# Attention with linear position bias, then a block-quantized gated feed-forward layer

A Trainium2 kernel in raw Bass, and a series of changes to it. Each change is traced through the code, then its result is given.

`plan()` gives every side job a unit number in `AT`, and each engine walks 272 units in that order, with 256 of them carrying attention scores and softmax for four batches. The array fills PSUM banks in two rings: `ST` is mostly emptied by ScalarE through `st_free`, and `MX` by VectorE through `mx_free`. Sixteen feed-forward pairs run between the scores: GpSimd and VectorE scale and round blocks of 16, and the array transposes and multiplies the results. Residual sums stay in `x_s`. SP stages the split query and key rows through DRAM, writes the row maxima back into `q_op`, and stores finished groups from two `o_s` buffers, all ordered by counting semaphores.

## The inputs

The reference program's inputs, by name, type and shape:

~~~text
L0_attn_inputs: float32 [4, 1024, 128]
L0_attn_Wq: float32 [128, 128]
L0_attn_bq: float32 [128]
L0_attn_Wk: float32 [128, 128]
L0_attn_bk: float32 [128]
L0_attn_Wv: float32 [128, 128]
L0_attn_bv: float32 [128]
L0_attn_Wo: float32 [128, 128]
L0_attn_bo: float32 [128]
L0_ffn_w_gate: float32 [352, 128]
L0_ffn_w_up: float32 [352, 128]
L0_ffn_w_down: float32 [128, 352]
~~~

## The kernel

This version passes the check below. Parts that the changes do not touch are left out, as marked.

~~~python
from contextlib import ExitStack
import concourse.bass as bass
from concourse import mybir
F32 = mybir.dt.float32
BF16 = mybir.dt.bfloat16
I32 = mybir.dt.int32
ALU = mybir.AluOpType
ACT = mybir.ActivationFunctionType
AX = mybir.AxisListType
P = 128
B, S, E = 4, 1024, 128
H = 16
D = E // H
I = 352
NT = B * S // P
GT = 4
NG = B * S // (GT * P)
GW = GT * P
QUADS = H // 4
KT = S // P
HALF = S // 2
UNITS = 2 * KT
NU = B * QUADS * UNITS
BLK = 16
IC = [(0, 128), (128, 128), (256, I - 256)]
LN_EPS = 1e-5
LN_TILES = [slice(0, KT), slice(KT, NT)]
SCALE = float(D) ** -0.5
SLOPES = [2.0 ** (-8.0 * (h + 1) / H) for h in range(H)]
ROUND = 1.5 * 2.0 ** 22
EXP_BITS = 0x7F800000
TWO_ONES = 1 + (0x3F80 / 2 ** 23)
Q_PART = [0, 0, 0, 1, 1, 2]
K_PART = [0, 1, 2, 0, 1, 0]
C = len(Q_PART)
HROWS = D * C
ROW_BIAS = HROWS
ROW_MAX = ROW_BIAS + 3
ROW_END = ROW_MAX + 2
XROWS = P // 2
assert len(K_PART) == C and ROW_END <= XROWS
W_GATE, W_UP, W_DOWN = 0, 3 * P, 6 * P
W_END = 6 * P + I
PW = 2 * P
JOB_0 = W_END + 2 * PW
PI = 2 * I
NP = NT // 2
QKV_IN = 16 * 6
W_IN = 16 * 7
X_LOADS = 4
PARTS_IN = 16 * 6
GATHERED = 16 * 4
BIAS_IN = 16 * 2
MAX_IN = 16 * 2
LEAD = 22
CHUNKS = 2 * B * QUADS * UNITS
HALVES = 2 * B * QUADS
FFN_FIRST, FFN_STEP = 6, 15
AT_END = ("turn", "pvT")
IN_DVE_RING = ("pvT", "bvo")
def turn_unit(m):
    return (16 * m + 15 - LEAD) // 2 + 1
def chunk(pos):
    m, c = divmod(pos, 16)
    n, half = divmod(m, 2)
    x, g, qt = c % 2, c // 8, c // 2 % 4
    return m, n // QUADS, n % QUADS, half, x, g, qt
def unit_of(U):
    n, u = divmod(U, UNITS)
    return n // QUADS, n % QUADS, u // KT, u % KT
HEAD = tuple((x, g) for x in ((LEAD + 1) % 2, LEAD % 2) for g in range(2))
LAST = (CHUNKS - LEAD) // 2
RINGED = LAST + 1
TAIL_BANKS = 5
def head(U, j):
    return HEAD[j] if U < LAST else HEAD[2 * (j % 2) + j // 2]
FROM_XT = {("gate", 0): 2, ("gate", 1): 4, ("up", 0): 7, ("up", 1): 9, ("hT", 0): 23, ("hT", 1): 26,
           ("down", 0): 28, ("down", 1): 31}
ROUNDED = 13
def norm_unit(b):
    return 1 if b == 1 else 60 * b - 59
def parts_unit(g):
    return 60 * (g // 2 - 1) + 16 + 15 * (g % 2)
def plan():
    at, busy = {}, set()
    def put(first, *job):
        place = job[0] in AT_END
        while (first, place) in busy:
            first += 1
        busy.add((first, place))
        at[job] = first
        return first
    for U, job in enumerate(("bvo", "gT", "uT", "dT")):
        put(U, job)
    for m in range(HALVES):
        if m >= LEAD // 16:
            put(turn_unit(m), "turn", m)
        put(KT * (m + 1) + (2 if m + 1 < HALVES else 1), "pvT", m)
    for p in range(NP):
        start = FFN_FIRST + FFN_STEP * p
        U = put(start, "xT", p)
        for kind, t in FROM_XT:
            U = U + (ROUNDED if (kind, t) == ("hT", 0) else 1)
            if p + 1 < NP or kind in ("gate", "up"):
                U = max(U, start + FROM_XT[kind, t])
            U = put(U, kind, p, t)
    for b in range(1, B):
        for g in (2 * b, 2 * b + 1):
            U = norm_unit(b) + 1 + 4 * (g % 2)
            for name in ("xnT", "q", "k"):
                U = put(U + 1, name, g)
            assert U < parts_unit(g)
            put(max(U, QUADS * UNITS * (b - 1) + 2) + 1, "v", g)
    U = 0
    for hb in range(2 * B):
        U = put(max(U, at["pvT", hb // 2 * 8 + 6 + hb % 2], at["down", 2 * hb + 1, 1] - 1) + 1, "ctxT", hb)
        for i in range(2):
            U = put(max(U, at["down", 2 * hb + 1, 1]) + 1 + i, "wo", hb, i)
    return at
AT = plan()
JOBS = {}
for _job, _unit in AT.items():
    JOBS.setdefault(_unit, []).append(_job)
def middle(U):
    return [job for job in JOBS.get(U, ()) if job[0] not in AT_END]
def end(U):
    return [job for job in JOBS.get(U, ()) if job[0] in AT_END]
def rings():
    act, dve = {}, {}
    def to_act(*key):
        act[key] = len(act)
    def to_dve(*key):
        dve[key] = len(dve)
    for g in range(2):
        for name in ("xnT", "q", "k", "v"):
            to_act(name, g)
    for pos in range(LEAD):
        to_dve("max", pos)
        if pos == 17:
            to_act("turn", 0)
    def to_ring(job):
        (to_dve if job[0] in IN_DVE_RING else to_act)(*job)
    for U in range(NU + 2 * KT):
        for i in range(2):
            if LEAD + 2 * U + i < CHUNKS:
                to_dve("max", LEAD + 2 * U + i)
            for j in (2 * i, 2 * i + 1):
                if U < NU:
                    to_act("exp", U, j)
            for job in middle(U) if i == 0 else ():
                to_ring(job)
        for job in end(U):
            to_ring(job)
    return act, dve
ST, MX = rings()
def attn_ffn(nc, x, wq, bq, wk, bk, wv, bv, wo, bo, wg, wu, wd, out):
    with ExitStack() as ctx:
        def sb(name, shape, dt):
            return ctx.enter_context(nc.sbuf_tensor(name, shape, dt))
        def psum(name, shape, dt):
            return ctx.enter_context(nc.psum_tensor(name, shape, dt))
        def sem(name):
            return ctx.enter_context(nc.semaphore(name))
# ... lines 164 to 191 left out
        q_rows = nc.dram_tensor("q_rows", [P, C, B * S], BF16, kind="Internal").ap()
        k_rows = nc.dram_tensor("k_rows", [P, C, B * S], BF16, kind="Internal").ap()
        bias_rows = nc.dram_tensor("bias_rows", [H, 3, S], BF16, kind="Internal").ap()
        m_rows = [nc.dram_tensor(f"m_rows{i}", [2, 2, 2, 4, P], BF16, kind="Internal").ap() for i in range(2)]
# ... lines 196 to 245 left out
        m_in = [sem(f"m_in{i}") for i in range(2)]
        st_full = sem("st_full")
        st_free = sem("st_free")
        mx_full = sem("mx_full")
        mx_free = sem("mx_free")
        pv_done = sem("pv_done")
        pv_kept = sem("pv_kept")
        bv_ok = sem("bv_ok")
        bo_ok = sem("bo_ok")
        xb_ok = sem("xb_ok")
        max_abs_ok = sem("max_abs_ok")
        inv_ok = sem("inv_ok")
        hid_ok = sem("hid_ok")
        down_ok = sem("down_ok")
        out_ok = sem("out_ok")
        last_out_ok = sem("last_out_ok")
        z_ok = sem("z_ok")
        pow_ok = sem("pow_ok")
        quant_ok = sem("quant_ok")
        stored = [sem(f"stored{i}") for i in range(2)]
        x_tok = x.rearrange("b (t p) e -> (b t) p e", p=P)
        out_tok = out.rearrange("b (t p) e -> (b t) p e", p=P)
        block = ctx.enter_context(nc.Block())
        def blocks(ap):
            return ap.rearrange("p (n k) -> p n k", k=BLK)
        def spread(ap):
            return ap.unsqueeze(2).to_broadcast([ap.shape[0], ap.shape[1], BLK])
        tail = ST["exp", RINGED, 0]
        pvT_slot = MX["pvT", HALVES - 2] % 2
        def bank(*key):
            n = ST[key]
            if n >= tail and (n - tail) % TAIL_BANKS < 2:
                return mx[1 - pvT_slot][:, 512 * ((n - tail) % TAIL_BANKS):][:, 0:512]
            i = (n if n < tail else tail + (n - tail) % TAIL_BANKS - 2) % 3
            return low[:, 512 * i:512 * i + 512]
        def slot(*key):
            return mx[pvT_slot if key == ("pvT", HALVES - 1) else MX[key] % 2]
        def pair_x(p):
            return xn_s[p // 4 % 2][:, p % 4 * PW:(p % 4 + 1) * PW]
        def head_rows(x, end):
            return slice(XROWS * x, XROWS * x + end)
        def job_cols(job):
            return JOB_0 if job == 0 else PI + (PW if job + 1 < NP else 0)
        def x_cols(job):
            first = W_END if job == 0 else PI
            return [(first + i * PW, p) for i, p in enumerate((0, 1) if job == 0 else (job + 1,)) if p < NP]
        @block.sync
        def _(sp):
            for i in range(2):
                sp.sem_inc(stored[i], 16)
            q_flat = q_rows.rearrange("r c s -> (r c) s")
            k_flat = k_rows.rearrange("r c s -> (r c) s")
            def x_load(g):
                sp.dma_start(x_s[:, g * GW:(g + 1) * GW].rearrange("p (t e) -> p t e", e=E),
                             x_tok[g * GT:(g + 1) * GT].rearrange("t p e -> p t e")).then_inc(
                                 x_in[g * X_LOADS // NG], 16)
            for g in range(2):
                x_load(g)
            for dst, src in ((wq_s, wq), (wk_s, wk), (wv_s, wv)):
                sp.dma_start(dst[:], src).then_inc(qkv_in, 16)
            for dst, src in ((bq_s, bq), (bk_s, bk), (bv_s, bv)):
                sp.dma_start(dst[:], src.rearrange("(p a) -> p a", a=1)).then_inc(qkv_in, 16)
            for g in range(2, NG):
                x_load(g)
            for base, w in ((W_GATE, wg), (W_UP, wu)):
# ... lines 311 to 313 left out
            sp.dma_start(w_all[:, W_DOWN:W_DOWN + I], wd).then_inc(w_in, 16)
            sp.dma_start(wo_s[:], wo).then_inc(w_in, 16)
            sp.dma_start(bo_s[:], bo.rearrange("(a e) -> a e", a=1).to_broadcast([P, E])).then_inc(w_in, 16)
            def part_rows(part):
                return slice(*((0, 3), (3, 5), (5, 6))[part])
            def q_part(g, part):
                to = q_rows[:, part_rows(part), g * GW:(g + 1) * GW]
                sp.dma_start(to, qk_p[g % 2][0][:, part:part + 1, :].to_broadcast([P, to.shape[1], GW])).then_inc(
                    parts_out[g % 2], 16)
            def k_parts(g, part):
                to = k_rows[:, part_rows(part), g * GW:(g + 1) * GW]
                sp.dma_start(to, qk_p[g % 2][1][:, 0:to.shape[1], :]).then_inc(parts_out[g % 2], 16)
            def parts_to_dram(g):
                sp.wait_ge(two_parts_ok, g + 1)
                q_part(g, 0)
                q_part(g, 1)
                k_parts(g, 1)
                k_parts(g, 2)
                sp.wait_ge(parts_ok, g + 1)
                q_part(g, 2)
                k_parts(g, 0)
            def gather(b, quad):
                r0, col = 32 * quad * C, b * S
                if b:
                    sp.wait_ge(st_free, ST["exp", ((b - 1) * QUADS + quad + 1) * UNITS - 1, 3] + 1)
                for i in range(2):
                    sp.wait_ge(parts_out[i], (b + 1) * PARTS_IN)
                for to, rows in ((q_op, q_flat), (k_op, k_flat)):
                    for x in range(2):
                        sp.dma_start(to[quad][XROWS * x:XROWS * x + HROWS, :, :],
                                     rows[r0:r0 + 4 * HROWS, col:col + S].rearrange(
                                         "(g x r) s -> x r g s", g=2, x=2)[x]).then_inc(gathered[quad], 16)
            def bias_rows_in(quad):
                for x in range(2):
                    sp.dma_start(k_op[quad][XROWS * x + ROW_BIAS:XROWS * x + ROW_MAX, :, :],
                                 bias_rows[4 * quad:4 * quad + 4].rearrange("(g x) c s -> x c g s", x=2)[x]).then_inc(
                                     bias_in[quad], 16)
            def max_rows(m):
                i, quad, half = m % 2, m // 2 % QUADS, m % 2
                sp.wait_ge(st_free, ST["turn", m] + 1)
                if m >= 2:
                    sp.wait_ge(m_in[i], m // 2 * MAX_IN)
                sp.dma_start(m_rows[i].rearrange("c x g t q -> (c x g t) q"), max_t[i][:]).then_inc(m_out[i], 16)
                sp.wait_ge(m_out[i], (m // 2 + 1) * 16)
                for part in range(2):
                    sp.dma_start(q_op[quad][ROW_MAX + part:P:XROWS, :, half * HALF:(half + 1) * HALF],
                                 m_rows[i][part].rearrange("x g t q -> x g (t q)")).then_inc(m_in[i], 16)
            def store(g, t0, t1):
                i = g % 2
                if g + 1 < NG:
                    sp.wait_ge(out_ok, 2 * g + t1 * 2 // GT)
                else:
                    sp.wait_ge(last_out_ok, t1 * 2 // GT)
                sp.dma_start(out_tok[g * GT + t0:g * GT + t1].rearrange("t p e -> p t e"),
                             o_s[i][:, t0 * P:t1 * P].rearrange("p (t e) -> p t e", e=E)).then_inc(stored[i], 16)
            sp.wait_ge(bias_ok, 1)
            sp.dma_start(bias_rows, bias_p).then_inc(bias_out, 16)
            sp.wait_ge(ones_ok, 1)
            sp.wait_ge(bias_out, 16)
            for quad in range(QUADS):
                bias_rows_in(quad)
            for g in range(2):
                parts_to_dram(g)
            for quad in range(QUADS):
                gather(0, quad)
            max_rows(0)
            for U in range(NU + 2 * KT):
                for job in JOBS.get(U - 1, ()):
                    if job[0] == "turn":
                        max_rows(job[1])
                for g in range(2, NG):
                    if parts_unit(g) + 6 == U:
                        parts_to_dram(g)
                for b in range(1, B):
                    for quad in range(QUADS):
                        if max(parts_unit(2 * b + 1) + 7, (b - 1) * QUADS * UNITS + (quad + 1) * UNITS + 1) == U:
                            gather(b, quad)
                for job in JOBS.get(U - 3, ()):
                    if job[0] == "wo" and job[2] == 1:
                        if job[1] + 1 < NG:
                            store(job[1], 0, GT)
            for t in (0, GT // 2):
                store(NG - 1, t, t + GT // 2)
            for i in range(2):
                sp.wait_ge(stored[i], 16 + 16 * NG // 2 + 16 * i)
        @block.gpsimd
        def _(pool):
            steps = [0]
            def mark(ins):
                steps[0] += 1
                ins.then_inc(pool_step, 1)
            def settle():
                pool.wait_ge(pool_step, steps[0])
            def link(ins):
                mark(ins)
                settle()
            link(nc.gpsimd.memset(ident[:], 0.0))
            nc.gpsimd.affine_select(out=ident[:], in_=ident[:], compare_op=ALU.not_equal, fill=1.0, base=0,
                                    pattern=[[-1, P]], channel_multiplier=1).then_inc(ident_ok, 1)
            link(nc.gpsimd.memset(slope[:], 0.0))
# ... lines 414 to 425 left out
            def last_parts(g):
                i = g % 2
                pool.wait_ge(two_parts_ok, g + 1)
                nc.gpsimd.tensor_tensor(qk_p[i][0][:, 2, :], qk_r[i][0], qk_p[i][0][:, 1, :], ALU.subtract)
                nc.gpsimd.tensor_tensor(qk_p[i][1][:, 2, :], qk_r[i][1], qk_p[i][1][:, 1, :],
                                        ALU.subtract).then_inc(parts_ok, 1)
# ... lines 432 to 435 left out
            pool.wait_ge(ident_ok, 1)
            nc.gpsimd.tensor_scalar(bv_w[:], ident[:], 0.0, bv_s[:, 0:1], ALU.mult, ALU.add).then_inc(bv_ok, 1)
            def scale_to_grid(job):
                pool.wait_ge(inv_ok, job + 1)
                w, values = (W_END, w_all) if job == 0 else (PI, hid)
                mark(nc.gpsimd.tensor_tensor(blocks(zb[:, 0:w]), blocks(values[:]), spread(inv[:, 0:w // BLK]), ALU.mult))
                for c, p in x_cols(job):
                    mark(nc.gpsimd.tensor_tensor(blocks(zb[:, c:c + PW]), blocks(pair_x(p)),
                                                 spread(inv[:, c // BLK:(c + PW) // BLK]), ALU.mult))
                settle()
                pool.sem_inc(z_ok, 1)
            def add_power(job):
                w = job_cols(job)
                z, m = zb[:, 0:w], mb[:, 0:w]
                pool.wait_ge(pow_ok, job + 1)
                link(nc.gpsimd.tensor_scalar(m, m, 1.0, ROUND, ALU.max, ALU.mult))
                link(nc.gpsimd.tensor_tensor(z, z, m, ALU.add))
            def take_power(job):
                w = job_cols(job)
                z, m = zb[:, 0:w], mb[:, 0:w]
                link(nc.gpsimd.tensor_tensor(z, z, m, ALU.subtract))
            def scale_back(job):
                if job == 0:
                    mark(nc.gpsimd.tensor_tensor(blocks(w_all[:]), blocks(zb[:, 0:W_END]), spread(sc[:, 0:W_END // BLK]),
                                                 ALU.mult))
                else:
                    n = PI // BLK
                    if job >= 2:
                        pool.wait_ge(st_full, ST["hT", job - 2, 1] + 1)
                    mark(nc.gpsimd.tensor_tensor(
                        hq[:, :, 0:I].rearrange("p t (n k) -> p t n k", k=BLK),
                        zb[:, 0:PI].rearrange("p (t n k) -> p t n k", t=2, k=BLK),
                        sc[:, 0:n].rearrange("p (t n) -> p t n", t=2).unsqueeze(3).to_broadcast([P, 2, n // 2, BLK]),
                        ALU.mult))
                for c, p in x_cols(job):
                    if p >= 2:
                        pool.wait_ge(st_full, ST["xT", p - 2] + 1)
                    mark(nc.gpsimd.tensor_tensor(blocks(xq[p % 2][:]), blocks(zb[:, c:c + PW]),
                                                 spread(sc[:, c // BLK:(c + PW) // BLK]), ALU.mult))
                settle()
                pool.sem_inc(quant_ok, 1)
            def add_bias(b):
                pool.wait_ge(bo_ok, 1)
                for i in range(2):
                    group = x_s[:, b * S + i * GW:b * S + (i + 1) * GW].rearrange("p (t e) -> p t e", e=E)
                    ins = nc.gpsimd.tensor_tensor(group, group, bo_s[:].unsqueeze(1).to_broadcast([P, GT, E]), ALU.add)
                ins.then_inc(xb_ok, 1)
            def normalize(g):
                b, i = g // 2, g % 2
                pool.wait_ge(ln_ok, 2)
                for t in range(GT):
                    c = (i * GT + t) * P
                    ins = nc.gpsimd.tensor_scalar(xn_s[b % 2][:, c:c + P], x_s[:, b * S + c:b * S + c + P],
                                                  rstd[:, g * GT + t:g * GT + t + 1], nmr[:, g * GT + t:g * GT + t + 1],
                                                  ALU.mult, ALU.add)
                ins.then_inc(xn_ok, 1)
            def three_parts(g, j, name):
# ... lines 493 to 504 left out
            def swish(p):
                pool.wait_ge(st_free, ST["gate", p, 1] + 1)
                link(nc.gpsimd.tensor_scalar(tanh_s[:], tanh_s[:], 1.0, None, ALU.add))
                link(nc.gpsimd.tensor_tensor(gate_s[:], tanh_s[:], gate_s[:], ALU.mult))
            def hidden(p, t):
                half = slice(t * I, (t + 1) * I)
                pool.wait_ge(st_free, ST["up", p, t] + 1)
                link(nc.gpsimd.tensor_tensor(hid[:, half], gate_s[:, half], up_s[:, half], ALU.mult))
                pool.sem_inc(hid_ok, 1)
            def add_down(p, t):
                to = x_s[:, p * PW + t * P:p * PW + (t + 1) * P]
                pool.wait_ge(st_free, ST["down", p, t] + 1)
                pool.wait_ge(xb_ok, p // 4 + 1)
                link(nc.gpsimd.tensor_tensor(to, to, down_s[:, t * P:(t + 1) * P], ALU.add))
                pool.sem_inc(down_ok, 1)
            def add_wo(hb, i):
                to = o_s[hb % 2][:, i * PW:(i + 1) * PW]
                pool.wait_ge(st_free, ST["wo", hb, i] + 1)
                nc.gpsimd.tensor_tensor(to, to, x_s[:, hb * GW + i * PW:hb * GW + (i + 1) * PW], ALU.add).then_inc(out_ok, 1)
            def max_parts(m):
                pool.wait_ge(mx_free, MX["max", 16 * m + 15] + 1)
                if m >= 2:
                    pool.wait_ge(st_full, ST["turn", m - 2] + 1)
                link(nc.gpsimd.tensor_copy(neg_parts[m % 2][:, 0:16], neg_max[m % 2][:]))
                link(nc.gpsimd.tensor_tensor(neg_parts[m % 2][:, 16:32], neg_max[m % 2][:], neg_parts[m % 2][:, 0:16],
                                             ALU.subtract))
                pool.sem_inc(parts_max_ok, 1)
            scale_to_grid(0)
            add_power(0)
            take_power(0)
            scale_back(0)
            link(nc.gpsimd.memset(v_op[1][:], 0.0))
            nc.gpsimd.memset(v_op[1][:, :, :, D:D + 1], 1.0).then_inc(v_zero_ok, 1)
            for U in range(NU + 2 * KT):
                b, u = divmod(U, QUADS * UNITS)
                for m in range(1, HALVES):
                    if U == turn_unit(m):
                        max_parts(m)
                if u == 2 and b < B:
                    add_bias(b)
                for job in JOBS.get(U - 1, ()):
                    if job[0] == "gate" and job[2] == 1:
                        swish(job[1])
                    elif job[0] == "up":
                        hidden(job[1], job[2])
                    elif job[0] == "down":
                        add_down(job[1], job[2])
                    elif job[0] == "wo" and job[1] + 1 < NG:
                        add_wo(job[1], job[2])
                for p in range(NP):
                    up = AT["up", p, 1]
                    if U == up + 5:
                        scale_to_grid(p + 1)
                    if U == up + 7:
                        add_power(p + 1)
                    if U == up + 9:
                        take_power(p + 1)
                    if U == up + 10:
                        scale_back(p + 1)
                for g in range(2, NG):
                    if U == norm_unit(g // 2):
                        normalize(g)
                    if U == parts_unit(g):
                        three_parts(g, 0, "q")
                    if U == parts_unit(g) + 2:
                        three_parts(g, 1, "k")
        @block.scalar
        def _(act):
            def std(part):
                act.wait_ge(var_ok, part + 1)
                ln_part = ln[:, :, LN_TILES[part]]
                nc.scalar.activation(ln_part[:, 1, :], ln_part[:, 0, :], ACT.Sqrt).then_inc(std_ok, 1)
            def full(*key):
                act.wait_ge(st_full, ST[key] + 1)
            def normalize(g):
                for t in range(GT):
                    ins = nc.scalar.activation(xn_s[0][:, (g * GT + t) * P:(g * GT + t + 1) * P],
                                               x_s[:, (g * GT + t) * P:(g * GT + t + 1) * P], ACT.Identity,
                                               scale=rstd[:, g * GT + t:g * GT + t + 1],
                                               bias=nmr[:, g * GT + t:g * GT + t + 1])
                ins.then_inc(xn_ok, 1)
            def keep_xnT(g):
                full("xnT", g)
                if g >= 2:
                    act.wait_ge(st_full, ST["v", g - 2] + 1)
                nc.scalar.copy(xnT_s[g % 2][:], bank("xnT", g)).then_inc(st_free, 1)
            def keep_q(g):
                full("q", g)
                if g >= 2:
                    act.wait_ge(parts_ok, g - 1)
                if g < 2:
                    nc.scalar.activation(qk_p[g][0][:, 0, :], bank("q", g), ACT.Identity, bias=bqs_s[:, 0:1], scale=SCALE)
                nc.scalar.activation(qk_f[g % 2][0][:], bank("q", g), ACT.Identity, bias=bqs_s[:, 0:1],
                                     scale=SCALE).then_inc(st_free, 1)
            def keep_k(g):
                full("k", g)
                if g < 2:
                    nc.scalar.activation(qk_p[g][1][:, 0, :], bank("k", g), ACT.Identity, bias=bk_s[:, 0:1])
                nc.scalar.activation(qk_f[g % 2][1][:], bank("k", g), ACT.Identity, bias=bk_s[:, 0:1]).then_inc(st_free, 1)
            def keep_v(g):
                b, i = g // 2, g % 2
                full("v", g)
                act.wait_ge(v_zero_ok, min(b, 1) + 1)
                if b >= 2:
                    act.wait_ge(pv_done, (b - 1) * QUADS * UNITS)
                nc.scalar.copy(v_op[b % 2][:, i * GT:(i + 1) * GT, :, 0:D].rearrange("p t h d -> p (t h) d"),
                               bank("v", g).rearrange("p (c d) -> p c d", d=D)).then_inc(st_free, 1)
            def exponential(U, j):
                if U < NU:
                    x, g = head(U, j)
                    full("exp", U, j)
                    nc.scalar.activation(probs[U % 3][:, 2 * g + x, :], bank("exp", U, j), ACT.Exp).then_inc(st_free, 1)
            def keep_turn(m):
                full("turn", m)
                if m >= 2:
                    act.wait_ge(m_out[m % 2], m // 2 * 16)
                nc.scalar.copy(max_t[m % 2][:], bank("turn", m)[0:32, 0:64].bitcast(BF16)).then_inc(st_free, 1)
            def job_on_scalar(job):
                kind, p = job[0], job[1] if len(job) > 1 else 0
                if kind == "xT":
                    full("xT", p)
                    if p:
                        act.wait_ge(st_full, ST["up", p - 1, 1] + 1)
                    nc.scalar.copy(xqT[:], bank("xT", p)[:, 0:PW]).then_inc(st_free, 1)
                elif kind == "gate":
                    t = job[2]
                    full("gate", p, t)
                    if p:
                        act.wait_ge(hid_ok, 2 * p)
                    nc.scalar.activation(tanh_s[:, t * I:(t + 1) * I], bank("gate", p, t)[:, 0:I], ACT.Tanh, scale=0.5)
                    nc.scalar.mul(gate_s[:, t * I:(t + 1) * I], bank("gate", p, t)[:, 0:I], 0.5).then_inc(st_free, 1)
                elif kind == "up":
                    t = job[2]
                    full("up", p, t)
                    if p:
                        act.wait_ge(hid_ok, 2 * p)
                    nc.scalar.copy(up_s[:, t * I:(t + 1) * I], bank("up", p, t)[:, 0:I]).then_inc(st_free, 1)
                elif kind == "down":
                    t = job[2]
                    full("down", p, t)
                    if p:
                        act.wait_ge(down_ok, 2 * p - 1 + t)
                    nc.scalar.copy(down_s[:, t * P:(t + 1) * P], bank("down", p, t)[:, 0:P]).then_inc(st_free, 1)
                elif kind == "wo" and p + 1 < NG:
                    i = job[2]
                    full("wo", p, i)
                    act.wait_ge(stored[p % 2], (p // 2 + 1) * 16)
                    nc.scalar.copy(o_s[p % 2][:, i * PW:(i + 1) * PW], bank("wo", p, i)[:, 0:PW]).then_inc(st_free, 1)
                elif kind == "hT":
                    t = job[2]
                    full("hT", p, t)
                    if p:
                        act.wait_ge(st_full, ST["down", p - 1, t] + 1)
                    nc.scalar.copy(hqT[t][:], bank("hT", p, t)[:, 0:3 * P]).then_inc(st_free, 1)
                elif kind == "xnT":
                    keep_xnT(p)
# ... lines 661 to 668 left out
                elif kind == "ctxT":
                    full("ctxT", p)
                    if p:
                        act.wait_ge(st_full, ST["wo", p - 1, 1] + 1)
                    nc.scalar.copy(ctxT_s[:], bank("ctxT", p)).then_inc(st_free, 1)
                elif kind in ("gT", "uT"):
                    full(kind)
                    nc.scalar.copy((gT_s if kind == "gT" else uT_s)[:], bank(kind)[:, 0:I]).then_inc(st_free, 1)
                elif kind == "dT":
                    full("dT")
# ... lines 679 to 714 left out
        def _(dve):
            count = [0]
            def mark(ins):
                count[0] += 1
                ins.then_inc(dve_step, 1)
            def settle():
                dve.wait_ge(dve_step, count[0])
            def link(ins):
                mark(ins)
                settle()
            def full(*key):
                dve.wait_ge(mx_full, MX[key] + 1)
            def norm_stats(part):
                tiles = LN_TILES[part]
                for load in range(tiles.start * X_LOADS // NT, tiles.stop * X_LOADS // NT):
                    dve.wait_ge(x_in[load], 16 * NG // X_LOADS)
                    for t in range(load * NT // X_LOADS, (load + 1) * NT // X_LOADS):
                        mark(nc.vector.bn_stats(stats[:, t, :], x_s[:, t * P:(t + 1) * P]))
# ... lines 733 to 735 left out
                settle()
                nc.vector.tensor_scalar(ln[:, 0, tiles], mv[:, tiles, 1], LN_EPS, None, ALU.add).then_inc(var_ok, 1)
            def norm_scale(part):
                tiles = LN_TILES[part]
# ... lines 740 to 749 left out
            def alibi():
                dve.wait_ge(dist_ok, 1)
                link(nc.vector.tensor_scalar(bias_f, dist, slope[:, 0:1], None, ALU.mult))
                link(nc.vector.tensor_copy(bias_p[:, 0, :], bias_f))
                link(nc.vector.tensor_tensor(dist, bias_f, bias_p[:, 0, :], ALU.subtract))
                link(nc.vector.tensor_copy(bias_p[:, 1, :], dist))
                nc.vector.tensor_tensor(bias_p[:, 2, :], dist, bias_p[:, 1, :], ALU.subtract).then_inc(bias_ok, 1)
            def two_parts(g):
                for j, name in ((0, "q"), (1, "k")):
                    dve.wait_ge(st_free, ST[name, g] + 1)
                    link(nc.vector.tensor_tensor(qk_r[g][j], qk_f[g][j][:], qk_p[g][j][:, 0, :], ALU.subtract))
                    ins = nc.vector.tensor_copy(qk_p[g][j][:, 1, :], qk_r[g][j])
                ins.then_inc(two_parts_ok, 1)
            def weight_maxima():
                dve.wait_ge(w_in, W_IN)
                dve.wait_ge(pad_ok, 2)
                n = W_END // BLK
                mark(nc.vector.tensor_reduce(am[:, 0:n], blocks(w_all[:]), AX.X, ALU.max, apply_absolute_value=True))
            def x_maxima(job):
                for c, p in x_cols(job):
                    dve.wait_ge(xn_ok, p // 2 + 1)
                    mark(nc.vector.tensor_reduce(am[:, c // BLK:(c + PW) // BLK], blocks(pair_x(p)), AX.X, ALU.max,
                                                 apply_absolute_value=True))
            def hidden_maxima(job, t):
                n = I // BLK
                dve.wait_ge(hid_ok, 2 * (job - 1) + t + 1)
                mark(nc.vector.tensor_reduce(am[:, t * n:(t + 1) * n], blocks(hid[:, t * I:(t + 1) * I]), AX.X, ALU.max,
                                             apply_absolute_value=True))
            def block_scales(job):
                n = job_cols(job) // BLK
                settle()
                if job:
                    dve.wait_ge(quant_ok, job)
                mark(nc.vector.tensor_scalar(sc[:, 0:n], am[:, 0:n], 1.0 / 6.0, 1e-12, ALU.mult, ALU.max))
                mark(nc.vector.tensor_scalar(scn[:, 0:n], am[:, 0:n], (1.0 + 2.0 ** -22) / 6.0, 1e-12,
                                             ALU.mult, ALU.max))
            def block_inverses(job):
                n = job_cols(job) // BLK
                settle()
                nc.vector.reciprocal(inv[:, 0:n], scn[:, 0:n]).then_inc(inv_ok, 1)
            def powers(job):
                w = job_cols(job)
                dve.wait_ge(z_ok, job + 1)
                nc.vector.tensor_scalar(mb[:, 0:w].bitcast(I32), zb[:, 0:w].bitcast(I32), EXP_BITS, None,
                                        ALU.bitwise_and).then_inc(pow_ok, 1)
            def reduce_chunk(pos):
# ... lines 796 to 798 left out
                if pos % 16 == 0 and m >= 2:
                    dve.wait_ge(parts_max_ok, m - 1)
                nc.vector.tensor_reduce(to, slot("max", pos)[:], AX.X, ALU.max, negate=True).then_inc(mx_free, 1)
                if pos == 15:
                    dve.wait_ge(mx_free, MX["max", pos] + 1)
                    link(nc.vector.tensor_copy(neg_parts[m % 2][:, 0:16], neg_max[m % 2][:]))
                    nc.vector.tensor_tensor(neg_parts[m % 2][:, 16:32], neg_max[m % 2][:], neg_parts[m % 2][:, 0:16],
                                            ALU.subtract).then_inc(parts_max_ok, 1)
            def job_on_vector(job):
                kind, p = job[0], job[1] if len(job) > 1 else 0
                if kind == "pvT":
                    b, quad, half = p // 8, p // 2 % QUADS, p % 2
                    full("pvT", p)
                    heads = slot("pvT", p)[:, 0:512].rearrange("p (t h c) -> p t h c", h=4, c=32)
                    if b >= 2 and quad == 0 and half == 0:
                        dve.wait_ge(st_full, ST["ctxT", 2 * b - 3] + 1)
                    link(nc.vector.reciprocal(pv_r[:].rearrange("p (t h) -> p t h", h=4), heads[:, :, :, D]))
# ... lines 816 to 820 left out
                elif kind == "bvo":
                    full("bvo")
                    link(nc.vector.tensor_tensor(bo_s[:], slot("bvo")[:, 0:P], bo_s[:], ALU.add))
                    dve.sem_inc(mx_free, 1)
                    dve.sem_inc(bo_ok, 1)
# ... lines 826 to 836 left out
            norm_scale(1)
            weight_maxima()
            x_maxima(0)
            block_scales(0)
            block_inverses(0)
            for pos in range(LEAD):
                if pos == 8:
                    powers(0)
                reduce_chunk(pos)
            def add_last_wo(hb, i):
                to = o_s[hb % 2][:, i * PW:(i + 1) * PW]
                dve.wait_ge(st_full, ST["wo", hb, i] + 1)
                dve.wait_ge(down_ok, 2 * NP)
                dve.wait_ge(stored[hb % 2], (hb // 2 + 1) * 16)
                nc.vector.tensor_tensor(to, bank("wo", hb, i)[:, 0:PW], x_s[:, hb * GW + i * PW:hb * GW + (i + 1) * PW],
                                        ALU.add).then_inc(last_out_ok, 1)
            for U in range(NU + 2 * KT):
                for i in range(2):
                    pos = LEAD + 2 * U + i
                    for job in middle(U) if i == 1 else ():
                        if job[0] in IN_DVE_RING:
                            job_on_vector(job)
                        elif job[0:2] == ("wo", NG - 1):
                            add_last_wo(job[1], job[2])
                    if pos < CHUNKS:
                        reduce_chunk(pos)
                    for p in range(NP):
                        up0, up1 = AT["up", p, 0], AT["up", p, 1]
                        if (U, i) == (up0 + 1, 1):
                            x_maxima(p + 1)
                        if (U, i) == (up0 + 2, 1):
# ... lines 868 to 879 left out
        def _(pe):
            def free_bank(*key):
                if ST[key] >= tail:
                    if ST[key] < tail + 2:
                        pe.wait_ge(mx_free, MX["max", CHUNKS - 1] + 1)
                    pe.wait_ge(st_free, ST[key] - TAIL_BANKS + 1)
                elif ST[key] >= 3:
                    pe.wait_ge(st_free, ST[key] - 2)
            def free_slot(*key):
                if key == ("pvT", HALVES - 1):
                    pe.wait_ge(mx_free, MX["pvT", HALVES - 2] + 1)
                elif MX[key] >= 2:
                    pe.wait_ge(mx_free, MX[key] - 1)
            def project(name, g):
                i = g % 2
                free_bank(name, g)
                if name == "xnT":
                    pe.wait_ge(xn_ok, g + 1)
                    for t in range(GT):
                        c = (i * GT + t) * P
                        ins = nc.tensor.transpose(bank("xnT", g)[:, t * P:(t + 1) * P], xn_s[g // 2 % 2][:, c:c + P], ident[:])
                    ins.then_inc(st_full, 1)
# ... lines 902 to 924 left out
            def turn(m):
                free_bank("turn", m)
                pe.wait_ge(ident_b_ok, 1)
                pe.wait_ge(parts_max_ok, m + 1)
                nc.tensor.transpose(bank("turn", m)[0:32, 0:64].bitcast(BF16), neg_parts[m % 2][:],
                                    ident_b[:]).then_inc(st_full, 1)
            def score(U, j):
                b, quad, half, kt = unit_of(U)
                x, g = head(U, j)
                r = head_rows(x, ROW_END)
                if j == 0 and kt == 0:
                    m = U // KT
                    pe.wait_ge(m_in[m % 2], (m // 2 + 1) * MAX_IN)
                free_bank("exp", U, j)
                nc.tensor.matmul(bank("exp", U, j), k_op[quad][r, g, kt * P:(kt + 1) * P],
                                 q_op[quad][r, g, half * HALF:(half + 1) * HALF], start=True, stop=True).then_inc(st_full, 1)
# ... lines 941 to 952 left out
            def job_on_array(job):
                kind, p = job[0], job[1] if len(job) > 1 else 0
                if kind == "xT":
                    free_bank("xT", p)
                    pe.wait_ge(quant_ok, max(p, 1))
                    for t in range(2):
                        ins = nc.tensor.transpose(bank("xT", p)[:, t * P:(t + 1) * P], xq[p % 2][:, t * P:(t + 1) * P], ident[:])
                    ins.then_inc(st_full, 1)
                elif kind == "gate":
                    t = job[2]
                    free_bank("gate", p, t)
                    pe.wait_ge(st_free, max(ST["xT", p], ST["gT",]) + 1)
                    nc.tensor.matmul(bank("gate", p, t)[:, 0:I], xqT[:, t * P:(t + 1) * P], gT_s[:],
                                     start=True, stop=True).then_inc(st_full, 1)
                elif kind == "up":
                    t = job[2]
                    free_bank("up", p, t)
                    pe.wait_ge(st_free, max(ST["xT", p], ST["uT",]) + 1)
                    nc.tensor.matmul(bank("up", p, t)[:, 0:I], xqT[:, t * P:(t + 1) * P], uT_s[:],
                                     start=True, stop=True).then_inc(st_full, 1)
# ... lines 973 to 980 left out
                elif kind == "down":
                    t = job[2]
                    free_bank("down", p, t)
                    pe.wait_ge(st_free, max(ST["hT", p, t], ST["dT",]) + 1)
                    for c, (_, n) in enumerate(IC):
                        ins = nc.tensor.matmul(bank("down", p, t)[:, 0:P], hqT[t][0:n, c * P:(c + 1) * P],
# ... lines 987 to 1061 left out
_INS = ["L0_attn_inputs", "L0_attn_Wq", "L0_attn_bq", "L0_attn_Wk", "L0_attn_bk", "L0_attn_Wv", "L0_attn_bv",
        "L0_attn_Wo", "L0_attn_bo", "L0_ffn_w_gate", "L0_ffn_w_up", "L0_ffn_w_down"]
_OUTS = [((B, S, E), "float32")]
def kernel(**inputs):
# ... lines 1066 to 1071 left out
    for name in _INS:
        a = _np.ascontiguousarray(inputs[name])
        arrays[f"in_{name}_dram"] = a
        args.append(nc.dram_tensor(f"in_{name}_dram", a.shape, _mybir.dt.from_np(a.dtype), kind="ExternalInput").ap())
    for i, (shape, dtype) in enumerate(_OUTS):
        dt = _mybir.dt.from_np(_np.dtype(dtype))
        args.append(nc.dram_tensor(f"out_{i}_dram", shape, dt, kind="ExternalOutput").ap())
# ... lines 1079 to 1082 left out
~~~

## The check

Each version is built for the chip and then run in the instruction-level simulator with its race detector on. The run must end, and the outputs must be finite and agree with the reference within bounds. A version can fail by a data race (a PSUM bank conflict among them), a semaphore race, a deadlock, NaN or inf, wrong values, a read of memory that it has not written, or a refusal by the build. The simulator fills memory that was never written with NaN and refuses most reads of bytes that still belong to an earlier tile.

## Change 1, to the kernel above

This one passes the check and is taken as given; some later changes start from it.

~~~diff
--- before.py
+++ after.py
@@ -52,10 +52,10 @@
 GATHERED = 16 * 4
 BIAS_IN = 16 * 2
 MAX_IN = 16 * 2
-LEAD = 22
+LEAD = 24
 CHUNKS = 2 * B * QUADS * UNITS
 HALVES = 2 * B * QUADS
-FFN_FIRST, FFN_STEP = 6, 15
+FFN_FIRST, FFN_LAST = 5, 237
 AT_END = ("turn", "pvT")
 IN_DVE_RING = ("pvT", "bvo")
 def turn_unit(m):
@@ -74,8 +74,8 @@
 TAIL_BANKS = 5
 def head(U, j):
     return HEAD[j] if U < LAST else HEAD[2 * (j % 2) + j // 2]
-FROM_XT = {("gate", 0): 2, ("gate", 1): 4, ("up", 0): 7, ("up", 1): 9, ("hT", 0): 23, ("hT", 1): 26,
-           ("down", 0): 28, ("down", 1): 31}
+FROM_XT = {("gate", 0): 1, ("gate", 1): 3, ("up", 0): 10, ("up", 1): 11, ("hT", 0): 21, ("hT", 1): 27,
+           ("down", 0): 28, ("down", 1): 29}
 ROUNDED = 13
 def norm_unit(b):
     return 1 if b == 1 else 60 * b - 59
@@ -97,13 +97,13 @@
             put(turn_unit(m), "turn", m)
         put(KT * (m + 1) + (2 if m + 1 < HALVES else 1), "pvT", m)
     for p in range(NP):
-        start = FFN_FIRST + FFN_STEP * p
+        start = FFN_FIRST + (FFN_LAST - FFN_FIRST) * p // (NP - 1)
         U = put(start, "xT", p)
-        for kind, t in FROM_XT:
-            U = U + (ROUNDED if (kind, t) == ("hT", 0) else 1)
-            if p + 1 < NP or kind in ("gate", "up"):
-                U = max(U, start + FROM_XT[kind, t])
-            U = put(U, kind, p, t)
+        for kind in ("gate", "up", "hT", "down"):
+            if kind == "hT":
+                U += ROUNDED - 1
+            for t in range(2):
+                U = put(max(U + 1, start + FROM_XT[kind, t]), kind, p, t)
     for b in range(1, B):
         for g in (2 * b, 2 * b + 1):
             U = norm_unit(b) + 1 + 4 * (g % 2)
@@ -258,7 +258,6 @@
         hid_ok = sem("hid_ok")
         down_ok = sem("down_ok")
         out_ok = sem("out_ok")
-        last_out_ok = sem("last_out_ok")
         z_ok = sem("z_ok")
         pow_ok = sem("pow_ok")
         quant_ok = sem("quant_ok")
@@ -360,10 +359,7 @@
                                  m_rows[i][part].rearrange("x g t q -> x g (t q)")).then_inc(m_in[i], 16)
             def store(g, t0, t1):
                 i = g % 2
-                if g + 1 < NG:
-                    sp.wait_ge(out_ok, 2 * g + t1 * 2 // GT)
-                else:
-                    sp.wait_ge(last_out_ok, t1 * 2 // GT)
+                sp.wait_ge(out_ok, 2 * g + t1 * 2 // GT)
                 sp.dma_start(out_tok[g * GT + t0:g * GT + t1].rearrange("t p e -> p t e"),
                              o_s[i][:, t0 * P:t1 * P].rearrange("p (t e) -> p t e", e=E)).then_inc(stored[i], 16)
             sp.wait_ge(bias_ok, 1)
@@ -849,7 +845,7 @@
                 dve.wait_ge(down_ok, 2 * NP)
                 dve.wait_ge(stored[hb % 2], (hb // 2 + 1) * 16)
                 nc.vector.tensor_tensor(to, bank("wo", hb, i)[:, 0:PW], x_s[:, hb * GW + i * PW:hb * GW + (i + 1) * PW],
-                                        ALU.add).then_inc(last_out_ok, 1)
+                                        ALU.add).then_inc(out_ok, 1)
             for U in range(NU + 2 * KT):
                 for i in range(2):
                     pos = LEAD + 2 * U + i
~~~

## Change 2, on top of change 1

~~~diff
--- before.py
+++ after.py
@@ -52,10 +52,10 @@
 GATHERED = 16 * 4
 BIAS_IN = 16 * 2
 MAX_IN = 16 * 2
-LEAD = 24
+LEAD = 22
 CHUNKS = 2 * B * QUADS * UNITS
 HALVES = 2 * B * QUADS
-FFN_FIRST, FFN_LAST = 5, 237
+FFN_FIRST, FFN_LAST = 6, 228
 AT_END = ("turn", "pvT")
 IN_DVE_RING = ("pvT", "bvo")
 def turn_unit(m):
~~~

The change sets LEAD back to 22 and starts the feed-forward pairs between units 6 and 228. Two things are to be checked: whether consecutive pairs, now sometimes 14 units apart, hand over xqT, hid, hq and hqT in an order all engines can follow, and whether the last down, ctxT and wo jobs take tail banks only after their earlier contents are consumed.

Starts are 14 apart at pairs 1, 6 and 11, and the shifts they cause are as large around pair 12 as anywhere. `up` (12, 1) lands on unit 198 and `xT` (13) on 199, still behind it. `scale_to_grid(13)` at 203 precedes `hidden` (13, 0) at 209; `hT` (12, 1) at 212 precedes `scale_back(14)` at 219; `down` (12, 0) at 213 precedes `hT` (13, 0) at 222. Those hand-overs hold. In the tail `free_bank` waits for the entry five places back, the bank's previous user, and for the first two tail entries, whose banks come from `mx`, also for chunk 511 in `MX`, so that holds too.

The fault is in `out_ok`. `pvT` (30) at 250 puts `ctxT` (6) at 251. Pair 15 holds 252, 255, 256 and 257, so `wo` (6, 0) goes to 253 and `wo` (6, 1) to 258, behind `down` (15, 1) at 257. GpSimd raises `down_ok` to 32 first; `add_wo` (6, 1) is its last addition and raises only `out_ok`. `add_last_wo` waits for `st_full`, `down_ok` and `stored[1]`, while `store(6)` raises `stored[0]`. Thirteen counts from GpSimd and one from Vector can meet `store(6)`'s wait for 14, with the second half of `o_s[0]` unfinished.

Verdict: it fails with a semaphore race.

Result: the version failed with a semaphore race.

~~~text
SemaphoreRace: DVE (I-6341) increments semaphore 151:out_ok from 14 to 15 and is not ordered after SP (I-462)'s wait for it >= 14, which can be met by Pool (I-1645) (incremented it to 14) and also by this update: on hardware the wait may pass after either.
~~~

## Change 3, on top of change 1

~~~diff
--- before.py
+++ after.py
@@ -52,10 +52,10 @@
 GATHERED = 16 * 4
 BIAS_IN = 16 * 2
 MAX_IN = 16 * 2
-LEAD = 24
+LEAD = 22
 CHUNKS = 2 * B * QUADS * UNITS
 HALVES = 2 * B * QUADS
-FFN_FIRST, FFN_LAST = 5, 237
+FFN_FIRST, FFN_LAST = 6, 229
 AT_END = ("turn", "pvT")
 IN_DVE_RING = ("pvT", "bvo")
 def turn_unit(m):
@@ -76,7 +76,7 @@
     return HEAD[j] if U < LAST else HEAD[2 * (j % 2) + j // 2]
 FROM_XT = {("gate", 0): 1, ("gate", 1): 3, ("up", 0): 10, ("up", 1): 11, ("hT", 0): 21, ("hT", 1): 27,
            ("down", 0): 28, ("down", 1): 29}
-ROUNDED = 13
+ROUNDED = 12
 def norm_unit(b):
     return 1 if b == 1 else 60 * b - 59
 def parts_unit(g):
@@ -549,13 +549,13 @@
                         add_wo(job[1], job[2])
                 for p in range(NP):
                     up = AT["up", p, 1]
+                    if U == up + 3:
+                        scale_to_grid(p + 1)
                     if U == up + 5:
-                        scale_to_grid(p + 1)
+                        add_power(p + 1)
                     if U == up + 7:
-                        add_power(p + 1)
-                    if U == up + 9:
                         take_power(p + 1)
-                    if U == up + 10:
+                    if U == up + 8:
                         scale_back(p + 1)
                 for g in range(2, NG):
                     if U == norm_unit(g // 2):
@@ -607,7 +607,7 @@
                                bank("v", g).rearrange("p (c d) -> p c d", d=D)).then_inc(st_free, 1)
             def exponential(U, j):
                 if U < NU:
-                    x, g = head(U, j)
+                    x, g = HEAD[j]
                     full("exp", U, j)
                     nc.scalar.activation(probs[U % 3][:, 2 * g + x, :], bank("exp", U, j), ACT.Exp).then_inc(st_free, 1)
             def keep_turn(m):
~~~

The change resets LEAD to 22, shifts the feed-forward schedule, runs GpSimd's quantization steps two units earlier, and indexes HEAD[j] directly in exponential. Two things are to be checked: whether scale_to_grid, add_power and scale_back can wait at their new units without blocking work their producers need, and whether exponential writes each probs slice for the same x and g that score used in every unit.

`scale_to_grid(p + 1)` now waits for `inv_ok` at up + 3, and Vector's maxima need `hid_ok`, which GpSimd raises in `hidden` (p, 1) at up + 1. `add_power` waits for `pow_ok`, which `powers` gives after `z_ok` from two units before. `scale_back(p + 1)`, at start + 19, asks for `hT` (p - 1, 1), at most start + 13. As far as the printed lines show, these waits look back, so the first place holds.

`HEAD` is (1, 0), (1, 1), (0, 0), (0, 1) and `LAST` is 245. From unit 245 `score` takes `head(U, j)`, the order `HEAD[0]`, `HEAD[2]`, `HEAD[1]`, `HEAD[3]`, while `exponential` takes `HEAD[j]`. At j = 1 the bank holds (0, 0) and is written to slot `2 * g + x` = 3; at j = 2 it holds (1, 1) and goes to slot 0. Units 245 to 255 are batch 3, quad 3: key tiles 5 to 7 of half 0 and all of half 1. Heads 12 and 15 trade places there, with slopes 2^-6.5 and 2^-8. In half 0 each of the two slots even mixes both heads over the key tiles. No order is broken, but batch 3's outputs are wrong.

Verdict: it gives wrong values.

Result: the version gave wrong values.

~~~text
output 0 (4, 1024, 128): relative error 3.758e-02 (under 2e-2 is asked for); farthest at (3, 900, 26): 2.319742202758789 for 3.4718644618988037
~~~

## Change 4, on top of change 1

~~~diff
--- before.py
+++ after.py
@@ -52,10 +52,10 @@
 GATHERED = 16 * 4
 BIAS_IN = 16 * 2
 MAX_IN = 16 * 2
-LEAD = 24
+LEAD = 22
 CHUNKS = 2 * B * QUADS * UNITS
 HALVES = 2 * B * QUADS
-FFN_FIRST, FFN_LAST = 5, 237
+FFN_FIRST, FFN_LAST = 6, 229
 AT_END = ("turn", "pvT")
 IN_DVE_RING = ("pvT", "bvo")
 def turn_unit(m):
~~~

The change sets LEAD back to 22 and starts the feed-forward pairs between units 6 and 229. Two things are to be checked: whether turn_unit, HEAD, LAST and the tail banks derived from LEAD stay consistent across the engines, and whether plan() with the new starts places each quantization, projection and output job so that no engine waits on work behind it in its own order.

`LEAD = 22` is even, as 24 is, so `HEAD` keeps its order, and `score` and `exponential` both call `head(U, j)`. Vector reduces chunk 16m + 15 in unit 8m - 4, `turn_unit(m)` is 8m - 3, and SP's `max_rows(m)` runs at 8m - 2, before half m's scores at 8m. Chunk 511 falls in unit 244, `LAST` is 245, and the tail opens at unit 246. `pvT` (30), at 250, follows chunk 511 directly in `MX`, so `mx[1 - pvT_slot]` last held chunk 511. The first two tail entries wait for `MX["max", CHUNKS - 1] + 1`.

Pair 15 starts at 229: `up` (15, 1) is at 240, `hT` at 253 and 256, `down` at 257 and 258. `scale_back(16)` at 250 needs `hT` (14, 1), at 241. `add_bias(3)` at 194 precedes `add_down` for `down` (12, 0), at 212. `ctxT` (6) takes 251 and `wo` (6) takes 252 and 254, so `add_wo` (6, 1) precedes the `add_down` that lifts `down_ok` to 32. GpSimd's cores work in order (the Trainium skill, GPSIMD Engine Reference), so Vector's `out_ok` counts come fifteenth and sixteenth.

Verdict: it passes the check.

Result: the version passed the check.

## Change 5, on top of change 4

~~~diff
--- before.py
+++ after.py
@@ -534,7 +534,7 @@
             for U in range(NU + 2 * KT):
                 b, u = divmod(U, QUADS * UNITS)
                 for m in range(1, HALVES):
-                    if U == turn_unit(m):
+                    if U == turn_unit(m) - 1:
                         max_parts(m)
                 if u == 2 and b < B:
                     add_bias(b)
@@ -545,7 +545,7 @@
                         hidden(job[1], job[2])
                     elif job[0] == "down":
                         add_down(job[1], job[2])
-                    elif job[0] == "wo" and job[1] + 1 < NG:
+                    elif job[0] == "wo":
                         add_wo(job[1], job[2])
                 for p in range(NP):
                     up = AT["up", p, 1]
~~~

The change runs max_parts one unit earlier on GpSimd and lets GpSimd call add_wo for the last group too. Two things are to be checked: whether max_parts' mx_free wait can be met without GpSimd work queued behind it, and whether the last group's add_wo has a reachable st_free threshold and leaves o_s and out_ok correct beside add_last_wo.

`max_parts(m)` now runs at unit 8m - 4 and waits for `MX["max", 16 * m + 15] + 1`. Vector reduces that chunk in its own unit 8m - 4, second slot. The printed wait of `reduce_chunk` on GpSimd, `parts_max_ok` at m - 1, asks for `max_parts(m - 2)`, sixteen units behind. This wait is met.

`ST` has 1259 entries: 9 before the loop, 1024 `exp`, 31 `turn`, 3 weight transposes, 144 feed-forward, 24 projections, 8 `ctxT` and 16 `wo`. The last two are `wo` (7, 0) and (7, 1), numbers 1257 and 1258. ScalarE's branch is `elif kind == "wo" and p + 1 < NG`, so it frees neither: `st_free` ends at 1257. Vector reads those banks in `add_last_wo` and raises `out_ok`. GpSimd's `add_wo` (7, 0) waits for `ST["wo", hb, i] + 1`, 1258. ScalarE has no free left to give, so GpSimd's program never ends, nor does the run.

A second fault lies behind that wait: the call would add `x_s` to an `o_s` that Vector completes itself and count `out_ok` past 16. It is not reached, because the addition cannot start.

Verdict: it deadlocks.

Result: the version deadlocked.

~~~text
DeadlockException: Deadlock detected!
simulate(): machine quiescent with 7 timeline(s) still parked — deadlock:
  Core 0: PL is stuck at I-1647 (TensorTensor, kernel.py:519): st_free (Sem139) is 1257 and must be >= 1258. Everything found on this core that adds to it has run; ACT I-4777 (TensorCopy, kernel.py:669) is the last in program order.
  Core 0: PE is stuck at I-12493 (EventSemaphore, just after kernel.py:1008): barrier_Pool_Activation_PE_DVE_SP_release (Sem97) is 0 and must be >= 1. PL I-12500 (EventSemaphore) would add 4, but comes 5 instructions after I-1647, where PL is stuck.
  Core 0: ACT is stuck at I-12491 (EventSemaphore, just after kernel.py:669): barrier_Pool_Activation_PE_DVE_SP_release (Sem97) is 0 and must be >= 1. PL I-12500 (EventSemaphore) would add 4, but comes 5 instructions after I-1647, where PL is stuck.
[cut]
~~~
